# A change to a kernel

A Trainium2 kernel in raw Bass. Each change is traced through the code before it is run; then its result is given, and at the end why.

## The inputs

From the reference program:

~~~python
kernel_name = 'mk_hybrid_d2_jaxref_r8_23c462'
~~~

The reference program's inputs, by name, type and shape:

~~~text
L0_attn_a_x: float32 [8, 512, 128]
L0_attn_a_Wq: float32 [128, 64]
L0_attn_a_Wk: float32 [128, 64]
L0_attn_a_Wv: float32 [128, 128]
L0_attn_a_Wgk1: float32 [128, 16]
L0_attn_a_Wgk2: float32 [16, 64]
L0_attn_a_bgk2: float32 [64]
L0_attn_a_Wg: float32 [128, 128]
L0_attn_a_gnw: float32 [8]
L0_attn_a_Wo: float32 [128, 128]
L0_attn_b_q_w: float32 [128, 128]
L0_attn_b_q_b: float32 [128]
L0_attn_b_k_w: float32 [128, 128]
L0_attn_b_k_b: float32 [128]
L0_attn_b_v_w: float32 [128, 128]
L0_attn_b_v_b: float32 [128]
L0_attn_b_out_w: float32 [128, 128]
L0_attn_b_out_b: float32 [128]
L0_attn_b_proj: float32 [32, 8]
L0_attn_b_gamma: float32 [128]
L0_attn_b_beta: float32 [128]
L0_ffn_W1: float32 [512, 128]
L0_ffn_W2: float32 [128, 512]
L0_ffn_ln_g: float32 [128]
L0_ffn_ln_b: float32 [128]
L0_ffn_router_W: float32 [64, 128]
L0_ffn_router_b: float32 [64]
L0_ffn_raw_U: float32 [64, 128]
L0_ffn_raw_V: float32 [64, 128]
L0_ffn_gamma: float32 [1, 1, 128]
L1_attn_a_Wq: float32 [256, 128]
L1_attn_a_Wk: float32 [256, 128]
L1_attn_a_Wv: float32 [1024, 128]
L1_attn_a_Wo: float32 [128, 1024]
L1_attn_b_norm_w: float32 [128]
L1_attn_b_in_proj_w: float32 [772, 128]
L1_attn_b_conv_w: float32 [512, 4]
L1_attn_b_conv_b: float32 [512]
L1_attn_b_dt_bias: float32 [4]
L1_attn_b_A_log: float32 [4]
L1_attn_b_D: float32 [4]
L1_attn_b_gnorm_w: float32 [256]
L1_attn_b_out_proj_w: float32 [128, 256]
L1_ffn_wq: float32 [128, 128]
L1_ffn_wk: float32 [128, 128]
L1_ffn_wv: float32 [128, 128]
L1_ffn_wo: float32 [128, 128]
L1_ffn_w_router: float32 [128, 8]
L1_ffn_wg: float32 [8, 128, 384]
L1_ffn_wu: float32 [8, 128, 384]
L1_ffn_wd: float32 [8, 384, 128]
L1_ffn_g1: float32 [128]
L1_ffn_g2: float32 [128]
~~~

## The kernel

This version passes the check below. Parts that the changes do not touch are left out, as marked.

~~~python
from contextlib import ExitStack
import concourse.bass as bass
from concourse import mybir
import numpy as np
F32 = mybir.dt.float32
BF16 = mybir.dt.bfloat16
ALU = mybir.AluOpType
ACT = mybir.ActivationFunctionType
AX = mybir.AxisListType.X
P = 128
SEQS, SEQ_LEN, DIM = 8, 512, 128
TILES = SEQ_LEN // P
HEADS = 16
STAGES = "gla ffn favor ffn taylor moe ssd moe"
class Steps:
    def __init__(self, eng, sem, s, per):
        self.eng, self.sem, self.s, self.per, self.n = eng, sem, s, per, 0
    def __call__(self, ins):
        ins.then_inc(self.sem, 1)
        self.n += 1
        self.eng.wait_ge(self.sem, self.s * self.per + self.n)
    def end(self):
        assert self.n == self.per, (self.n, self.per)
# ... lines 24 to 145 left out
class Norm:
    def __init__(self, nc, ctx, k, name, eps, rms=False):
        sb = lambda n, shape: ctx.enter_context(nc.sbuf_tensor(f"{name}_{n}", shape, F32))
        sem = lambda n: k.semaphore(ctx, f"{name}_{n}")
# ... lines 150 to 152 left out
        self.dve_step, self.act_step = sem("dve_step"), sem("act_step")
        self.var_ready, self.guess_ready, self.rows_ready = sem("var_ready"), sem("guess_ready"), sem("rows_ready")
    def stats(self, dve, s, rows):
        nc, per = self.nc, 7 if self.rms else 5
        self.step = Steps(dve, self.dve_step, s, per)
        for t in range(TILES):
            last = nc.vector.bn_stats(self.stats_[:, t, :], rows(t))
# ... lines 160 to 169 left out
    def first_guess(self, act, s):
        nc = self.nc
        act.wait_ge(self.var_ready, s + 1)
        nc.scalar.activation(self.guess[:, :], self.mean_var[:, :, 1], ACT.Ln, bias=self.k.const(self.eps)).then_inc(self.act_step, 1)
        act.wait_ge(self.act_step, s + 1)
        nc.scalar.activation(self.guess[:, :], self.guess[:, :], ACT.Exp, scale=-0.5).then_inc(self.guess_ready, 1)
    def scale(self, dve, s, out, rows):
        nc, step = self.nc, self.step
        dve.wait_ge(self.guess_ready, s + 1)
        step(refine_rsqrt(nc, step, self.rstd[:, :], self.mean_var[:, :, 1], self.eps, self.guess[:, :], self.tmp[:, :]))
        for t in range(TILES):
            if self.rms:
                last = nc.vector.tensor_scalar(out(t), rows(t), self.rstd[:, t:t + 1], None, ALU.mult)
            else:
                last = nc.vector.tensor_scalar(out(t), rows(t), self.mean_var[:, t, 0:1], self.rstd[:, t:t + 1],
                                               ALU.subtract, ALU.mult)
        last.then_inc(self.rows_ready, 1)
        step.end()
def transpose_tiles(nc, pe, bank, rows, ident):
    for t in range(TILES):
        r = rows(t)
        last = nc.tensor.transpose(bank[:, t * P:(t + 1) * P], r, ident)
    return last
class InputNorm:
    def __init__(self, nc, ctx, k, name, eps, second_eps=None):
        sb = lambda n, shape: ctx.enter_context(nc.sbuf_tensor(f"{name}_{n}", shape, F32))
        sem = lambda n: k.semaphore(ctx, f"{name}_{n}")
        self.nc, self.k, self.eps = nc, k, [eps] + [second_eps] * (second_eps is not None)
        self.rows = SEQS * TILES
        self.phases = slice(0, TILES), slice(TILES, self.rows)
        self.row_stats, self.mean_var = sb("stats", [P, self.rows, 6]), sb("mean_var", [P, self.rows, 2])
        self.var = sb("var", [P, self.rows])
        self.guess, self.tmp = sb("guess", [P, self.rows]), sb("tmp", [P, self.rows])
        self.rstd = [sb(f"rstd{n}", [P, self.rows]) for n in range(len(self.eps))]
# ... lines 204 to 206 left out
    def statistics(self, dve, phase):
        nc = self.nc
        if phase == 0:
            self.step = Steps(dve, self.vector_step, 0, 0)
        step, ready = self.step, phase * len(self.eps)
        rows = self.phases[phase]
        for at in range(rows.start, rows.stop, TILES):
# ... lines 214 to 216 left out
        for t in range(rows.start, rows.stop):
            last = nc.vector.bn_aggr(self.mean_var[:, t, :], self.row_stats[:, t, :])
        step(last)
        var, guess, tmp = self.var[:, rows], self.guess[:, rows], self.tmp[:, rows]
        rstd = [r[:, rows] for r in self.rstd]
        nc.vector.tensor_copy(var, self.mean_var[:, rows, 1]).then_inc(self.var_ready, 1)
# ... lines 223 to 232 left out
    def first_guesses(self, act, phase):
        nc, rows = self.nc, self.phases[phase]
        for n, eps in enumerate(self.eps):
            ready = phase * len(self.eps) + n + 1
            act.wait_ge(self.var_ready, ready)
            nc.scalar.activation(self.guess[:, rows], self.var[:, rows], ACT.Ln, bias=self.k.const(eps)).then_inc(self.scalar_step, 1)
            act.wait_ge(self.scalar_step, ready)
            nc.scalar.activation(self.guess[:, rows], self.guess[:, rows], ACT.Exp, scale=-0.5).then_inc(self.guess_ready, 1)
    def scale(self, s, out, n=0, signal=None):
        for t in range(TILES):
            row = bass.ds(s * TILES + t, 1)
            last = self.nc.vector.tensor_scalar(out(t), self.k.x[:, row, :], self.mean_var[:, row, 0], self.rstd[n][:, row],
                                                ALU.subtract, ALU.mult)
        last.then_inc(signal or self.rows_ready[n], 1)
def gla_stage(nc, k, n_stage):
    with ExitStack() as ctx:
        sb = lambda name, shape: ctx.enter_context(nc.sbuf_tensor("gla_" + name, shape, F32))
        sem = lambda name: k.semaphore(ctx, "gla_" + name)
# ... lines 251 to 259 left out
        dve_step, act_step, gate_step, out_taken = (sem(n) for n in ("dve_step", "act_step", "gate_step", "out_taken"))
# ... lines 261 to 267 left out
        po, pg, pm, py = p_tile[0]
        pxT, pz = p_tile[1][0:2]
        w = k.w
        with nc.Block() as block:
            @block.vector
            def _(dve):
                k.await_parameters(dve, "gla")
                outer.statistics(dve, 0)
                def log_decay(s):
                    dve.wait_ge(zlog_ready, s + 1)
                    nc.vector.scalar_tensor_tensor(gate_log[:, :], gate[:, :], 0.0, gate_log[:, :], ALU.min,
                                                   ALU.subtract).then_inc(zmin_ready, 1)
                def sequence(s, more):
                    step = Steps(dve, dve_step, s, 2)
# ... lines 282 to 302 left out
                    step.end()
# ... lines 304 to 311 left out
            def _(act):
# ... lines 313 to 321 left out
                def decays(s):
                    step = Steps(act, gate_step, s, 3)
# ... lines 324 to 327 left out
                    step(nc.scalar.activation(gate_abs[:, :], gate_abs[:, :], ACT.Exp, scale=-1.0))
                    nc.scalar.activation(gate_log[:, :], gate_abs[:, :], ACT.Ln, bias=k.const(1.0)[0:64, :]).then_inc(zlog_ready, 1)
                    act.wait_ge(zmin_ready, s + 1)
                    nc.scalar.activation(decay[:, :], gate_log[:, :], ACT.Exp, scale=1 / 16).then_inc(decay_ready, 1)
                    step.end()
                def sequence(s, more):
                    step = Steps(act, act_step, s, 2)
# ... lines 335 to 344 left out
                    step(nc.scalar.activation(olog[:, :], pm[:, :], ACT.Ln, bias=k.const(1e-5)))
                    nc.scalar.activation(orstd[:, :], olog[:, :], ACT.Exp, scale=-0.5).then_inc(orstd_ready, 1)
# ... lines 347 to 353 left out
                    step.end()
# ... lines 355 to 411 left out
def ffn_stage(nc, k, n_stage):
    NB = 64
    LOG1P = log1p_series()
    with ExitStack() as ctx:
        sb = lambda name, shape: ctx.enter_context(nc.sbuf_tensor(f"ffn{n_stage}_{name}", shape, F32))
        sem = lambda name: k.semaphore(ctx, f"ffn{n_stage}_{name}")
# ... lines 418 to 428 left out
        chain_step, dve_step, act_step, out_taken = (sem(n) for n in ("chain_step", "dve_step", "act_step", "out_taken"))
# ... lines 430 to 435 left out
        pxT, pyT, pr, pz, ph0, ph1, plat, py = k.banks
        latent = plat[:, 0:TILES * NB].rearrange("p (t n) -> p t n", n=NB)
        router_out = pr[:, 0:TILES * NB].rearrange("p (t n) -> p t n", n=NB)
        with nc.Block() as block:
            @block.vector
            def _(dve):
                k.await_parameters(dve, "ffn")
                step = Steps(dve, norms_ready, 0, 0)
# ... lines 444 to 454 left out
                def route(s):
                    step = Steps(dve, chain_step, s, 16)
# ... lines 457 to 476 left out
                    step.end()
                def sequence(s, more):
                    step = Steps(dve, dve_step, s, 5)
# ... lines 480 to 483 left out
                    step(nc.vector.reciprocal(factor[:, :], factor[:, :]))
# ... lines 485 to 495 left out
                    step.end()
# ... lines 497 to 504 left out
            def _(act):
# ... lines 506 to 511 left out
                nc.scalar.activation(inv_norms[:, :], norms[:, :], ACT.Ln).then_inc(unit_ready, 1)
                act.wait_ge(unit_ready, 3)
                nc.scalar.activation(inv_norms[:, :], inv_norms[:, :], ACT.Exp, scale=-0.5).then_inc(inv_guess, 1)
# ... lines 515 to 520 left out
                def exp_and_gelu(s):
                    step = Steps(act, act_step, s, 1)
# ... lines 523 to 525 left out
                    nc.scalar.activation(u[:, :, :], u[:, :, :], ACT.Exp, scale=-1.0).then_inc(u_ready, 1)
                    step.end()
# ... lines 528 to 592 left out
def favor_stage(nc, k, n_stage):
# ... lines 594 to 598 left out
    with ExitStack() as ctx:
        sb = lambda name, shape: ctx.enter_context(nc.sbuf_tensor("favor_" + name, shape, F32))
        sem = lambda name: k.semaphore(ctx, "favor_" + name)
# ... lines 602 to 615 left out
        dve_step, set_up, pool_set_up, xin_ready = sem("dve_step"), sem("set_up"), sem("pool_set_up"), sem("xin_ready")
# ... lines 617 to 622 left out
        p_sum, p_add, p_t = k.banks[0:2], k.banks[2], k.banks[3]
        p_feat = k.banks[4:8]
        p_qk, p_v = (p_add, p_t), p_add
        p_den, p_out = p_sum, p_sum[0]
        def by_tile(ap):
            return ap.rearrange("p (a e c) -> p a e c", a=2, c=GROUP * VW)[:, :, 0:4:3, :]
        with nc.Block() as block:
            @block.gpsimd
            def _(pool):
                nc.gpsimd.memset(vals[:, :, :], 0.0).then_inc(pool_set_up, 1)
                nc.gpsimd.memset(state[:, :, :], 0.0).then_inc(set_up, 1)
                pool.wait_ge(pool_set_up, 1)
                nc.gpsimd.memset(vals[:, 0:TILES * HEADS, P - VW + D:P - VW + D + 1], 1.0).then_inc(set_up, 1)
# ... lines 636 to 646 left out
            def _(dve):
                k.await_parameters(dve, "favor")
                nc.vector.tensor_scalar(biases[:, 0, :], w("favor_q_b2"), SCALE, None, ALU.mult).then_inc(set_up, 1)
                nc.vector.tensor_scalar(biases[:, 1, :], w("favor_k_b2"), SCALE, None, ALU.mult).then_inc(set_up, 1)
                outer.statistics(dve, 0)
                dve.wait_ge(set_up, 4)
# ... lines 653 to 658 left out
                def sequence(s, more):
                    step = Steps(dve, dve_step, s, 8)
                    for c in range(TILES):
# ... lines 662 to 668 left out
                        if c < TILES - 1:
# ... lines 670 to 673 left out
                            rows = added[:, :, :].rearrange("p (a e) v -> p a e v", e=2)
                            if c == 0:
                                nc.vector.tensor_copy(by_tile(state[:, 1, :]), rows).then_inc(state_ready, 1)
                            else:
                                dve.wait_ge(state_ready, s * (TILES - 1) + c)
                                nc.vector.tensor_tensor(by_tile(state[:, (c + 1) % 2, :]), by_tile(state[:, c % 2, :]), rows, ALU.add).then_inc(state_ready, 1)
                        if c == 1 and more:
                            outer.scale(s + 1, lambda t: xn[:, t, :])
                    for n in range(2):
                        dve.wait_ge(den_done, s * 2 + n + 1)
                        step(nc.vector.reciprocal(inv_den[:, n, :], p_den[n][:, :]))
# ... lines 685 to 702 left out
                    step.end()
# ... lines 704 to 711 left out
            def _(act):
# ... lines 713 to 715 left out
                act.wait_ge(set_up, 4)
# ... lines 717 to 719 left out
                def queries_and_keys(s):
                    for n in range(4):
                        out, bank = (q, kk)[n // 2], p_qk[n % 2]
                        act.wait_ge(qk_done, s * 4 + n + 1)
                        for rows, func in ((slice(0, 64), ACT.Identity), (slice(64, P), ACT.Square)):
                            nc.scalar.activation(out[rows, n % 2, :], bank[rows, :], func, scale=SCALE,
                                                 bias=biases[rows, n // 2, n % 2:n % 2 + 1]).then_inc(qk_ready, 1)
                def features(s):
                    for n in range(UNITS):
                        act.wait_ge(feat_done, s * UNITS + n + 1)
                        bank = p_feat[n % 4][:, :]
                        exp = lambda out, bias: nc.scalar.activation(out, bank, ACT.Exp, bias=bias)
# ... lines 732 to 745 left out
                def sequence(s, more):
                    if more:
                        turn_rows(s + 1)
                    for n in range(2):
                        act.wait_ge(sum_done, (s + 1) * TILES)
                        nc.scalar.copy(attn[:, n, :], p_sum[n][:, :]).then_inc(sum_ready, 1)
# ... lines 752 to 759 left out
            def _(pe):
                k.await_parameters(pe, "favor")
                mm = nc.tensor.matmul
                pe.wait_ge(set_up, 4)
# ... lines 764 to 792 left out
                def sequence(s, more):
# ... lines 794 to 798 left out
                                pe.wait_ge(feat_ready, (s + 1) * UNITS)
                                pe.wait_ge(own_ready, (s * TILES + g + 1) * 2)
                            else:
                                pe.wait_ge(weight_ready, (s * TILES + c - 1) * TILES + g + 1)
                            mm(p_feat[g][:, :], kf[:, g, tokens], qf_own[:, g * GROUP:(g + 1) * GROUP, tokens],
                               start=True, stop=True).then_inc(score_done, 1)
                    def add_chunk(c):
                        if c == 0:
                            pe.wait_ge(v_ready, s + 1)
                        else:
                            pe.wait_ge(state_ready, s * (TILES - 1) + c)
                        for g in range(TILES):
                            n = c * HEADS + g * GROUP
                            last = mm(p_add[:, g * GROUP * VW:(g + 1) * GROUP * VW], kf_tok[:, c, g * P:(g + 1) * P],
                                      vals[:, n:n + GROUP, P - VW:P], start=True, stop=True)
                        last.then_inc(added_done, 1)
                    def sums(c):
                        tokens = slice(c * P, (c + 1) * P)
                        if c > 0:
                            pe.wait_ge(state_ready, s * (TILES - 1) + c)
                            for g in range(TILES):
                                mm(p_sum[g // 2][:, tokens], state[:, c % 2, g * P:(g + 1) * P], qf[:, g, tokens],
                                   start=False, stop=True, skip_group_check=True)
                        else:
                            pe.wait_ge(out_read, s + 1)
                        for h in range(HEADS):
                            g, r = h // GROUP, h % GROUP
                            if r == 0:
                                pe.wait_ge(weight_ready, (s * TILES + c) * TILES + g + 1)
                            at = (c * HEADS + h) * P + P - VW - h % PER * VW
                            first = c == 0 and h % PER == 0
                            last = mm(p_sum[h // PER][:, tokens], flat[:, at:at + P], weights[:, c % 2, g, r * P:(r + 1) * P],
                                      start=first, stop=first, skip_group_check=not first)
                        last.then_inc(sum_done, 1)
                    scores(0)
                    for c in range(TILES):
                        if c < TILES - 1:
                            add_chunk(c)
                            scores(c + 1)
                        elif more:
                            turn_rows(s + 1)
                        sums(c)
                    if more:
                        project_qk(s + 1)
                    for n in range(2):
                        pe.wait_ge(sum_ready, s * 2 + n + 1)
                        mm(p_den[n][:, :], w("favor_den"), attn[:, n, :], start=True, stop=True).then_inc(den_done, 1)
                    if more:
                        project_v(s + 1)
                        features(s + 1, 0, 5)
                    pe.wait_ge(attn_ready, (s + 1) * 2)
                    for t in range(TILES):
                        for n in range(2):
                            last = mm(p_out[:, t * P:(t + 1) * P], attn[:, n, t * P:(t + 1) * P], w("favor_out_rows")[:, n * P:(n + 1) * P],
                                      start=(n == 0), stop=(n == 1))
                    last.then_inc(out_done, 1)
                    if more:
                        features(s + 1, 5, UNITS)
                turn_rows(0)
                project_qk(0)
                project_v(0)
                features(0, 0, UNITS)
                with pe.Fori(0, SEQS - 1) as s:
                    sequence(s, True)
                sequence(SEQS - 1, False)
def taylor_stage(nc, k, n_stage):
    D = 64
    C = 32.0 ** -0.5
    PAIRS = HEADS // 2
    BUFFERS = 3
    UNITS = 1 + 4 + 2 * TILES
    BY_KEYS = [(0, 0), (1, 0), (2, 0), (1, 384)]
    USED, FLAT = (512, 512, 256), (0, 512, 1024)
    with ExitStack() as ctx:
        sb = lambda name, shape: ctx.enter_context(nc.sbuf_tensor("taylor_" + name, shape, F32))
        sem = lambda name: k.semaphore(ctx, "taylor_" + name)
        w = k.w
        outer = InputNorm(nc, ctx, k, "taylor_outer", 1e-5)
        xin, xinT = sb("xin", [P, TILES, P]), sb("xinT", [P, 512])
        qs, q_own, ks = sb("q", [P, 2, 512]), sb("q_own", [P, HEADS, 512]), sb("k", [P, 2, 512])
# ... lines 879 to 885 stand in the diff
        p_score, p_sum, p_out = k.banks[0:3], k.banks[3:7], k.banks[7]
        p_unit = p_score
        low, high = slice(0, D), slice(D, 2 * D)
        def values_of(tile, half):
            pairs = vals[:, tile, half * 8:half * 8 + 8, :].rearrange("p (r e) (c d) -> p r (e c) d", e=2, c=2)
            return pairs[:, :, 0:4:3, :]
        with nc.Block() as block:
            @block.gpsimd
            def _(pool):
                nc.gpsimd.memset(vals[:, :, :, :], 1.0).then_inc(set_up, 1)
            @block.vector
            def _(dve):
# ... lines 898 to 904 stand in the diff
                            part = weights[:, h % BUFFERS, FLAT[b]:FLAT[b] + USED[b]]
                            nc.vector.scalar_tensor_tensor(part, part, 0.5, w("taylor_causal")[:, FLAT[b]:FLAT[b] + USED[b]], ALU.add,
                                                           ALU.mult).then_inc(weight_ready, 1)
# ... lines 908 to 918 stand in the diff
                            normalise(h // 2 - 1)
                        if h == HEADS // 2 and more:
                            outer.scale(s + 1, lambda t: xin[:, t, :])
                    normalise(PAIRS - 1)
                    dve.wait_ge(out_done, (s + 1) * PAIRS)
                    xs = k.x[:, bass.ds(s * TILES, TILES), :]
                    step(nc.vector.tensor_tensor(xs, xs, p_out[:, :].rearrange("p (t d) -> p t d", d=P), ALU.add))
                    carry_wait(nc, k.spare).then_inc(out_taken, 1)
                    step.end()
                outer.scale(0, lambda t: xin[:, t, :])
                outer.statistics(dve, 1)
                carry_wait(nc, k.spare).then_inc(out_taken, 1)
                with dve.Fori(0, SEQS - 1) as s:
                    sequence(s, True)
                sequence(SEQS - 1, False)
            @block.scalar
            def _(act):
                k.await_parameters(act, "taylor")
                nc.scalar.preload_act_table_set("natural_log_exp_and_others")
                outer.first_guesses(act, 0)
                act.wait_ge(set_up, 1)
                def take(s, first, last):
                    for n in range(first, last):
                        act.wait_ge(unit_done, s * UNITS + n + 1)
                        bank = p_unit[n % 3]
                        if n == 0:
                            ins = nc.scalar.copy(xinT[:, :], bank[:, :])
                        elif n <= 2:
                            ins = nc.scalar.copy(qs[:, n - 1, :], bank[:, :])
                        elif n <= 4:
                            ins = nc.scalar.copy(ks[:, n - 3, :], bank[:, :])
                        else:
                            ins = nc.scalar.copy(values_of((n - 5) // 2, (n - 5) % 2), bank[:, :].rearrange("p (r e d) -> p r e d", e=2, d=D))
                        ins.then_inc(unit_taken, 1)
                def own(s, h):
                    if h == 0:
                        act.wait_ge(unit_taken, s * UNITS + 3)
# ... lines 956 to 961 stand in the diff
                            act.wait_ge(y_ready, (s * PAIRS + n - 1) * 2)
# ... lines 963 to 968 stand in the diff
                        for b in range(3):
                            act.wait_ge(score_done, (s * HEADS + h) * 3 + b + 1)
                            nc.scalar.activation(weights[:, h % BUFFERS, FLAT[b]:FLAT[b] + USED[b]], p_score[b][:, 0:USED[b]], ACT.Square,
                                                 bias=k.const(4.0 / 32.0 ** 0.5), scale=C).then_inc(square_ready, 1)
                        if h + 3 < HEADS:
                            own(s, h + 3)
                        if h >= 2:
                            denominators(h - 2)
                    if more:
                        take(s + 1, 0, 3)
                    denominators(HEADS - 2)
                    denominators(HEADS - 1)
                    if more:
                        take(s + 1, 3, 5)
# ... lines 983 to 988 stand in the diff
                for h in range(3):
                    own(0, h)
                take(0, 5, UNITS)
                with act.Fori(0, SEQS - 1) as s:
                    sequence(s, True)
                sequence(SEQS - 1, False)
            @block.tensor
            def _(pe):
                k.await_parameters(pe, "taylor")
                mm = nc.tensor.matmul
                def fill(s, first, last):
                    for n in range(first, last):
                        bank = p_unit[n % 3]
                        if n >= 3:
                            pe.wait_ge(unit_taken, s * UNITS + n - 2)
                        if n == 0:
                            pe.wait_ge(outer.rows_ready[0], s + 1)
                            ins = transpose_tiles(nc, pe, bank, lambda t: xin[:, t, :], w("ident"))
                        elif n <= 4:
                            if n == 1:
                                pe.wait_ge(unit_taken, s * UNITS + 1)
                            weight = w(("taylor_wq", "taylor_wk")[(n - 1) // 2])[:, (n - 1) % 2 * P:((n - 1) % 2 + 1) * P]
                            ins = mm(bank[:, :], weight, xinT[:, :], start=True, stop=True)
                        else:
                            t, half = (n - 5) // 2, (n - 5) % 2
                            ins = mm(bank[:, :], xinT[:, t * P:(t + 1) * P], w("taylor_wv")[:, half * 512:(half + 1) * 512], start=True, stop=True)
                        ins.then_inc(unit_done, 1)
                def sequence(s, more):
                    def scores(h):
                        if h == 0:
                            pe.wait_ge(unit_taken, (s + 1) * UNITS)
                        pe.wait_ge(own_ready, s * HEADS + h + 1)
                        for b in range(3):
                            if h > 0:
                                pe.wait_ge(square_ready, (s * HEADS + h - 1) * 3 + b + 1)
                            for j in range(TILES):
                                if BY_KEYS[j][0] == b:
                                    c = BY_KEYS[j][1]
                                    last = mm(p_score[b][:, c:c + 512 - j * P], ks[:, h // 8, j * P:(j + 1) * P], q_own[:, h, j * P:512],
                                              start=True, stop=True)
                            last.then_inc(score_done, 1)
                    def sums(h):
                        if h >= 4:
                            pe.wait_ge(y_ready, (s * PAIRS + h // 2 - 1) * 2)
                        for j in range(TILES):
                            b, c = BY_KEYS[j]
                            pe.wait_ge(weight_ready, (s * HEADS + h) * 3 + b + 1)
                            last = mm(p_sum[h % 4][:, j * P:512], vals[:, j, h, :], weights[:, h % BUFFERS, FLAT[b] + c:FLAT[b] + c + 512 - j * P],
                                      start=(j == 0), stop=(j == 0), skip_group_check=(j > 0))
                        last.then_inc(sum_done, 1)
                    def output(n):
                        if n == 0:
                            pe.wait_ge(out_taken, s + 1)
                        pe.wait_ge(y_ready, (s * PAIRS + n + 1) * 2)
                        for t in range(TILES):
                            first = n == 0 and t == 0
                            last = mm(p_out[:, t * P:(t + 1) * P], y[:, n % 2, t * P:(t + 1) * P], w("taylor_wo")[:, n * P:(n + 1) * P],
                                      start=first, stop=first, skip_group_check=not first)
                        last.then_inc(out_done, 1)
                    scores(0)
                    scores(1)
                    for h in range(HEADS - 1):
                        if h + 2 < HEADS:
                            scores(h + 2)
                        sums(h)
                        if h >= 4 and h % 2 == 0:
                            output(h // 2 - 2)
                    if more:
                        pe.wait_ge(square_ready, (s + 1) * HEADS * 3)
                        fill(s + 1, 0, 3)
                    sums(HEADS - 1)
                    if more:
                        fill(s + 1, 3, 5)
                    output(PAIRS - 2)
                    if more:
                        fill(s + 1, 5, UNITS)
                    output(PAIRS - 1)
                fill(0, 0, UNITS)
                with pe.Fori(0, SEQS - 1) as s:
                    sequence(s, True)
                sequence(SEQS - 1, False)
def moe_stage(nc, k, n_stage):
    D, VW = 8, 16
    PER = P // VW
    PAIRS = HEADS // 2
# ... lines 1074 to 1081 left out
    with ExitStack() as ctx:
        sb = lambda name, shape, dt=F32: ctx.enter_context(nc.sbuf_tensor(f"moe{n_stage}_{name}", shape, dt))
        sem = lambda name: k.semaphore(ctx, f"moe{n_stage}_{name}")
# ... lines 1085 to 1093 left out
        q_stack, k_stack = sb("q_stack", [P, HEADS, 512], BF16), sb("k_stack", [P, PAIRS, 512], BF16)
        stacker = sb("stacker", [P, PAIRS, 6, P], BF16)
# ... lines 1096 to 1107 left out
        dve_step, rotate_step, split_step, set_up, pool_set_up = (sem(n) for n in ("dve_step", "rotate_step", "split_step", "set_up", "pool_set_up"))
# ... lines 1109 to 1118 left out
        p_row, p_score, p_sum, p_t = k.banks[0:2], k.banks[2:5], k.banks[5:7], k.banks[7]
# ... lines 1120 to 1123 left out
        with nc.Block() as block:
            @block.gpsimd
            def _(pool):
                nc.gpsimd.memset(vals[:, :, :], 0.0).then_inc(pool_set_up, 1)
                nc.gpsimd.memset(turned_max[:, :, :], 0.0).then_inc(set_up, 1)
                pool.wait_ge(pool_set_up, 1)
                nc.gpsimd.memset(vals[:, 0:TILES * HEADS, P - VW + D:P - VW + D + 1], 1.0).then_inc(set_up, 1)
            @block.vector
            def _(dve):
                k.await_parameters(dve, "moe")
                nc.vector.tensor_copy(pick[:, :].rearrange("p (r m) -> p r m", m=P), w("attn_pick").unsqueeze(2).broadcast_to([P, GROUP, P])).then_inc(set_up, 1)
                nc.vector.tensor_copy(future[:, :], w("future")).then_inc(set_up, 1)
                nc.vector.tensor_copy(ident[:, :], w("ident")).then_inc(set_up, 1)
                outer.statistics(dve, 0)
                def rotate(s, n):
                    step = Steps(dve, rotate_step, s * 2 + n, 2)
# ... lines 1140 to 1146 left out
                    step.end()
# ... lines 1148 to 1151 left out
                def split(s, n):
                    step = Steps(dve, split_step, s * 2 + n, 3)
                    rest, parts = qk[:, n, :], (q_parts, k_parts)[n]
                    step(nc.vector.tensor_copy(parts[:, 0, :], rest))
                    step(nc.vector.tensor_tensor(rest, rest, parts[:, 0, :], ALU.subtract))
                    step(nc.vector.tensor_copy(parts[:, 1, :], rest))
                    nc.vector.tensor_tensor(parts[:, 2, :], rest, parts[:, 1, :], ALU.subtract).then_inc(part_ready, 1)
                    step.end()
                def query_stacks(s, n):
                    dve.wait_ge(stack_done, (s * PAIRS + n) * 2 + 2)
# ... lines 1162 to 1164 left out
                def sequence(s, more):
                    step = Steps(dve, dve_step, s, HEADS // GROUP + 2 + 13)
                    def row_max(h):
# ... lines 1168 to 1175 left out
                        if h % GROUP == GROUP - 1:
# ... lines 1177 to 1180 left out
                            nc.vector.tensor_tensor(low, biggest[:, :, heads], high, ALU.subtract).then_inc(split_ready, 1)
# ... lines 1182 to 1186 left out
                    for n in range(2):
                        dve.wait_ge(den_done, s * 2 + n + 1)
                        step(nc.vector.reciprocal(inv_den[:, n, :], p_den[n][:, :]))
# ... lines 1190 to 1204 left out
                    nc.vector.tensor_tensor(hrT_parts[:, 1, :], hrT[:, :], hrT_parts[:, 0, :], ALU.subtract).then_inc(low_ready, 1)
# ... lines 1206 to 1219 left out
                    nc.vector.tensor_tensor(e_top[:, :, :], top[:, :, :], largest, ALU.subtract).then_inc(top_ready, 1)
                    dve.wait_ge(e_ready, s + 1)
                    step(nc.vector.reduce_sum(e_sum[:, :], e_top[:, :, :], AX))
                    step(nc.vector.reciprocal(e_sum[:, :], e_sum[:, :]))
                    step(nc.vector.tensor_tensor(e_top[:, :, 0:2], e_top[:, :, 0:2], e_sum[:, :].unsqueeze(2).broadcast_to([P, TILES, 2]), ALU.mult))
                    step(nc.vector.tensor_tensor(e_sum[:, :], e_top[:, :, 0], e_top[:, :, 1], ALU.add))
                    step(nc.vector.reciprocal(e_sum[:, :], e_sum[:, :]))
# ... lines 1227 to 1265 left out
                    step.end()
# ... lines 1267 to 1273 left out
                for n in range(PAIRS):
# ... lines 1275 to 1279 left out
            def _(act):
                k.await_parameters(act, "moe")
                nc.scalar.preload_act_table_set("natural_log_exp_and_others")
                for n in range(PAIRS):
                    nc.scalar.activation(stacker[:, n, :, :], w("attn_stack").rearrange("p (j m) -> p j m", m=P), ACT.Identity,
                                         scale=w("attn_of_pair")[:, n:n + 1], bias=k.const(0.0)).then_inc(set_up, 1)
# ... lines 1286 to 1289 left out
                def key_stack(s, n):
                    act.wait_ge(stack_done, (s * PAIRS + n) * 2 + 1)
                    nc.scalar.copy(k_stack[:, n, :], p_stack[0][:, :]).then_inc(k_stack_ready, 1)
                def sequence(s, more):
# ... lines 1294 to 1297 left out
                    def take_sums(n):
                        act.wait_ge(sum_done, s * HEADS + (n + 1) * PER)
                        nc.scalar.copy(attn[:, n, :], p_sum[n][:, :]).then_inc(sum_ready, 1)
                    turn(0)
                    for h in range(HEADS):
                        if h >= 2:
                            act.wait_ge(sum_done, s * HEADS + h - 1)
                        for bank in range(3):
                            act.wait_ge(score_done, (s * HEADS + h) * 3 + bank + 1)
                            nc.scalar.activation(weights[:, h % 2, FLAT[bank]:FLAT[bank] + USED[bank]], p_score[bank][:, 0:USED[bank]],
                                                 ACT.Exp, scale=SCALE).then_inc(weight_ready, 1)
# ... lines 1309 to 1320 left out
                    nc.scalar.activation(e_top[:, :, :], e_top[:, :, :], ACT.Exp).then_inc(e_ready, 1)
# ... lines 1322 to 1332 left out
                for n in range(PAIRS):
# ... lines 1334 to 1338 left out
            def _(pe):
                k.await_parameters(pe, "moe")
                mm = nc.tensor.matmul
                pe.wait_ge(set_up, 5 + PAIRS)
# ... lines 1343 to 1352 left out
                def stacks(s, n):
                    if n == 0:
                        pe.wait_ge(part_ready, s * 2 + 2)
                    else:
                        pe.wait_ge(k_stack_ready, s * PAIRS + n)
# ... lines 1358 to 1362 left out
                def sequence(s, more):
                    def query_rows(h, parts=range(3)):
                        if h == 0:
                            pe.wait_ge(q_stack_ready, (s + 1) * HEADS)
                            pe.wait_ge(k_stack_ready, (s + 1) * PAIRS)
# ... lines 1368 to 1404 left out
                    def sums(h):
                        flat = vals[:, :, :].rearrange("p n v -> p (n v)")
                        for j in range(TILES):
# ... lines 1408 to 1410 left out
                            last = mm(p_sum[h // PER][:, j * P:512], flat[:, at:at + P], weights[:, h % 2, FLAT[bank] + c:FLAT[bank] + c + 512 - j * P],
# ... lines 1412 to 1492 left out
                for n in range(PAIRS):
# ... lines 1494 to 1497 left out
def ssd_stage(nc, k, n_stage):
    H, HD, INNER = 4, 64, 256
    LOG1P = log1p_series()
    with ExitStack() as ctx:
        sb = lambda name, shape: ctx.enter_context(nc.sbuf_tensor("ssd_" + name, shape, F32))
        sem = lambda name: k.semaphore(ctx, "ssd_" + name)
# ... lines 1504 to 1518 left out
        dve_step, conv_step, dt_step, act_step, set_up = (sem(n) for n in ("dve_step", "conv_step", "dt_step", "act_step", "set_up"))
# ... lines 1520 to 1525 left out
        off_done, add_done, diag_done, state_ready, y_ready, ynT_done, ynT_ready, out_done, out_taken, xin_ready = (
            sem(n) for n in ("off_done", "add_done", "diag_done", "state_ready", "y_ready", "ynT_done", "ynT_ready", "out_done", "out_taken", "xin_ready"))
# ... lines 1528 to 1530 left out
        with nc.Block() as block:
            @block.vector
            def _(dve):
                k.await_parameters(dve, "ssd")
                nc.vector.memset(padded[:, :, 0:3], 0.0).then_inc(set_up, 1)
                outer.statistics(dve, 0)
                def steps_of_time(s):
                    step = Steps(dve, dt_step, s, 11)
# ... lines 1539 to 1548 left out
                    step.end()
                def convolve(s, m):
                    step = Steps(dve, conv_step, s * 4 + m, 2)
# ... lines 1552 to 1559 left out
                    step.end()
                def sequence(s, more):
                    step = Steps(dve, dve_step, s, 22)
# ... lines 1563 to 1571 left out
                            last = nc.vector.tensor_scalar(after_da[:, b, h, :], w("after"), da[:, c, h:h + 1], None, ALU.mult)
# ... lines 1573 to 1584 left out
                    def back(c):
# ... lines 1586 to 1604 left out
                        nc.vector.tensor_tensor(yc, skip[:, b, :], zs[:, c, :], ALU.mult).then_inc(y_ready, 1)
                        if c < TILES - 1:
                            dve.wait_ge(state_ready, s * (TILES - 1) + c + 1)
                        dve.wait_ge(y_ready, s * TILES + c + 1)
# ... lines 1609 to 1625 left out
                    step.end()
# ... lines 1627 to 1636 left out
            def _(act):
                k.await_parameters(act, "ssd")
                nc.scalar.preload_act_table_set("natural_log_exp_and_others")
                act.wait_ge(set_up, 1)
                nc.scalar.activation(a_rate[:, :], w("ssd_a_log"), ACT.Exp).then_inc(set_up, 1)
                act.wait_ge(set_up, 2)
# ... lines 1643 to 1651 left out
                def exp_of_time(s):
                    step = Steps(act, act_step, s, 1)
                    act.wait_ge(raw_ready, s + 1)
                    step(nc.scalar.activation(u[:, :, :], raw[:, :, :], ACT.Abs))
                    nc.scalar.activation(u[:, :, :], u[:, :, :], ACT.Exp, scale=-1.0).then_inc(u_ready, 1)
                    step.end()
# ... lines 1658 to 1665 left out
                def sequence(s, more):
# ... lines 1667 to 1669 left out
                    for c in range(TILES):
                        b = c % 2
                        if c >= 2:
                            act.wait_ge(y_ready, s * TILES + c - 1)
# ... lines 1674 to 1676 left out
                        nc.scalar.activation(decays[:, b, :], p_small[:, 0:3 * H], ACT.Exp).then_inc(decays_ready, 1)
                        act.wait_ge(seg_done, s * TILES + c + 1)
                        nc.scalar.activation(seg[:, b, :, :], p_seg[:, :].rearrange("p (h i) -> p h i", i=P), ACT.Exp).then_inc(seg_ready, 1)
# ... lines 1680 to 1690 left out
                    if more:
                        act.wait_ge(y_ready, (s + 1) * TILES)
# ... lines 1693 to 1705 left out
            def _(pe):
# ... lines 1707 to 1726 left out
                def sequence(s, more):
# ... lines 1728 to 1755 left out
                    def back(c):
                        tokens = slice(c * P, (c + 1) * P)
                        if c > 0:
                            pe.wait_ge(state_ready, s * (TILES - 1) + c)
                            pe.wait_ge(y_ready, s * TILES + c)
# ... lines 1761 to 1808 left out
def program(nc, x_dram, w_dram, out_dram, places, groups, width):
    k = Kit(nc)
    with ExitStack() as ctx:
# ... lines 1812 to 1815 left out
        k.banks = [ctx.enter_context(nc.psum_tensor(f"bank{n}", [P, 512], F32)) for n in range(8)]
# ... lines 1817 to 1827 left out
        def w(name):
            at, rows, cols = places[name]
            group = next(g for g, (a, z) in groups.items() if a <= at < z)
            at -= groups[group][0]
            return held[group][0:rows, at:at + cols]
# ... lines 1833 to 1876 left out
        with ExitStack() as once:
# ... lines 1878 to 1881 left out
            with nc.Block() as block:
# ... lines 1883 to 1896 left out
                def _(dve):
                    for n, c in enumerate(chunks):
                        dve.wait_ge(chunk_loaded[n], 16)
                        dve.wait_ge(high_ready, n + 1)
                        nc.vector.tensor_tensor(k.expert_parts[:, 1, c], whole[:, c], k.expert_parts[:, 0, c], ALU.subtract).then_inc(low_ready, 1)
# ... lines 1902 to 1913 left out
def kernel(**inputs):
# ... lines 1915 to 1920 left out
    for name, (at, rows, cols) in places.items():
        packed[:rows, at:at + cols] = blocks[name]
# ... lines 1923 to 1929 left out
~~~

## The check

Each version is built for the chip and then run in the instruction-level simulator with its race detector on. The run must end, and the outputs must be finite and agree with the reference within bounds. A version can fail by a data race, a semaphore race, a deadlock, NaN or inf, wrong values, a read of memory that it has not written, or a refusal by the build. The simulator fills memory that was never written with NaN and refuses most reads of bytes that still belong to an earlier tile.

## Change 1, to the kernel above

~~~diff
--- before.py
+++ after.py
@@ -879,7 +879,8 @@
         vals = sb("vals", [P, TILES, HEADS, 2 * D])
         weights = sb("weights", [P, BUFFERS, 1280])
         den, y = sb("den", [P, 2, 512]), sb("y", [P, 2, 512])
-        dve_step, set_up = sem("dve_step"), sem("set_up")
+        inv, residue = sb("inv", [P, 2, 512]), sb("residue", [P, 512])
+        dve_step, act_step, set_up, inv_ready = (sem(n) for n in ("dve_step", "act_step", "set_up", "inv_ready"))
         unit_done, unit_taken, own_ready = sem("unit_done"), sem("unit_taken"), sem("own_ready")
         score_done, square_ready, weight_ready, sum_done, den_ready, y_ready, out_done, out_taken = (
             sem(n) for n in ("score_done", "square_ready", "weight_ready", "sum_done", "den_ready", "y_ready", "out_done", "out_taken"))
@@ -898,7 +899,7 @@
                 k.await_parameters(dve, "taylor")
                 outer.statistics(dve, 0)
                 def sequence(s, more):
-                    step = Steps(dve, dve_step, s, PAIRS + 1)
+                    step = Steps(dve, dve_step, s, 2 * PAIRS + 1)
                     def weigh(h):
                         for b in range(3):
                             dve.wait_ge(square_ready, (s * HEADS + h) * 3 + b + 1)
@@ -908,11 +909,12 @@
                     def normalise(n):
                         if n >= 2:
                             dve.wait_ge(out_done, s * PAIRS + n - 1)
-                        dve.wait_ge(den_ready, (s * PAIRS + n + 1) * 2)
-                        step(nc.vector.reciprocal(den[:, n % 2, :], den[:, n % 2, :]))
+                        dve.wait_ge(inv_ready, s * PAIRS + n + 1)
+                        step(nc.vector.tensor_tensor(residue[:, :], den[:, n % 2, :], inv[:, n % 2, :], ALU.mult))
+                        step(nc.vector.scalar_tensor_tensor(residue[:, :], residue[:, :], 2.0, inv[:, n % 2, :], ALU.subtract, ALU.mult))
                         for e, rows in enumerate((low, high)):
-                            nc.vector.tensor_tensor(y[rows, n % 2, :], p_sum[(2 * n + e) % 4][rows, :], den[rows, n % 2, :],
-                                                    ALU.mult).then_inc(y_ready, 1)
+                            nc.vector.scalar_tensor_tensor(y[rows, n % 2, :], p_sum[(2 * n + e) % 4][rows, :], -1.0, residue[rows, :],
+                                                           ALU.mult, ALU.mult).then_inc(y_ready, 1)
                     for h in range(HEADS):
                         weigh(h)
                         if h % 2 == 1 and h >= 3:
@@ -956,6 +958,7 @@
                     nc.scalar.activation(q_own[:, h, :], qs[:, h // 8, :], ACT.Identity, scale=w("taylor_own")[:, h % 8:h % 8 + 1],
                                          bias=k.const(0.0)).then_inc(own_ready, 1)
                 def sequence(s, more):
+                    step = Steps(act, act_step, s, PAIRS)
                     def denominators(h):
                         n = h // 2
                         if n >= 2:
@@ -963,6 +966,10 @@
                         act.wait_ge(sum_done, s * HEADS + h + 1)
                         to, of = ((low, high), (high, low))[h % 2]
                         nc.scalar.activation(den[to, n % 2, :], p_sum[h % 4][of, :], ACT.Identity, bias=k.const(1e-12)[of, :]).then_inc(den_ready, 1)
+                        if h % 2 == 1:
+                            act.wait_ge(den_ready, (s * PAIRS + n + 1) * 2)
+                            step(nc.scalar.activation(inv[:, n % 2, :], den[:, n % 2, :], ACT.Ln))
+                            nc.scalar.activation(inv[:, n % 2, :], inv[:, n % 2, :], ACT.Exp, scale=-1.0).then_inc(inv_ready, 1)
                     for h in range(HEADS):
                         if h >= BUFFERS:
                             act.wait_ge(sum_done, s * HEADS + h - BUFFERS + 1)
@@ -983,6 +990,7 @@
                         for h in range(3):
                             own(s + 1, h)
                         take(s + 1, 5, UNITS)
+                    step.end()
                 take(0, 0, 3)
                 outer.first_guesses(act, 1)
                 take(0, 3, 5)
~~~

### Trace

1. The diff, hunk by hunk.
 - Hunk 1 adds SBUF tensors `inv` [P,2,512] and `residue` [P,512], and semaphores `act_step` and `inv_ready`.
 - Hunk 2 changes the Vector `Steps` count from `PAIRS + 1` (9) to `2 * PAIRS + 1` (17).
 - Hunk 3 rewrites `normalise`. The `den_ready` wait becomes an `inv_ready` wait, the reciprocal becomes two operations into `residue`, and the `y` writes become `scalar_tensor_tensor` on `p_sum` and `residue`.
 - Hunk 4 creates a ScalarE `Steps` on `act_step` with 8 per sequence.
 - Hunk 5 makes every odd head compute `inv` by Ln and then Exp, and increment `inv_ready`.
 - Hunk 6 adds `step.end()` to the ScalarE sequence.

2. Space. `inv` takes 2*512*4 = 4096 bytes per partition and `residue` takes 2048, so growth is 6 KiB. The persistent parameters and part of the tensors are left out, so no total can be formed. The two extra semaphores likewise join a set whose allocation is not fully printed. Neither growth gives a refusal by itself.

3. Step counts. `normalise` runs at h = 3, 5, ..., 15 (n = 0..6) and once more as `normalise(PAIRS - 1)`. That is 8 calls of 2 steps, plus the final residual add, giving 17. ScalarE calls `denominators` for heads 0..13 in the loop and 14, 15 after it; 8 of these are odd, so 8 steps match `PAIRS`. Both `end()` assertions hold, for `more` true and false alike. With s = 6 the last `act_step` wait in the loop is 6*8+8 = 56, and the unrolled sequence 7 starts at 57.

4. Arithmetic. With d the denominator and r = exp(-ln d), the first operation gives `residue` = d*r. The second gives (d*r - 2)*r, since `log_decay` uses the same order, in0 op0 scalar, op1 in1. The `y` operation gives (p_sum * -1) * residue = p_sum * r * (2 - d*r). This is one Newton step towards 1/d, and the signs cancel. A relative error near 1e-4 in r becomes about 1e-8.

5. Could Ln see zero or a negative number? `weigh` forms (square + 0.5) times the causal mask, and the denominator sums these through the ones in `vals`. Each query keeps its own token, so d is at least about 0.5. Ln is finite, and Exp(-ln d) is a moderate number. The set `natural_log_exp_and_others` is preloaded; the Trainium skill's ScalarE page says it holds both exp and ln, so the pair runs from one set.

6. Is every `inv` row written before it is read? `den[to]` is `low` for even heads and `high` for odd heads. For n = 0, heads 0 and 1 raise `den_ready` to 2, and `act.wait_ge(den_ready, (s * PAIRS + n + 1) * 2)` waits for 2. For n = 7 in sequence 0 it waits for 16 after the sixteenth increment. Ln then covers all 128 partitions, `step` waits for its completion, and Exp rewrites in place and raises `inv_ready`. No partition is left unwritten.

7. The removed Vector wait on `den_ready`. `inv_ready` at s*8+n+1 comes from an Exp that runs after ScalarE itself waited on both `den` writes. The Vector read of `den` is therefore still ordered behind them.

8. Reuse of `inv` and `den` slots. Pair n = 2 writes slot 0, last read by Vector for pair 0. The retained wait `(s * PAIRS + n - 1) * 2` demands `y_ready` 2 for n = 2. Both pair-0 `y` writes follow the awaited steps that read `den` and `inv`, so those reads are over. For pair 7 the wait is 12, covering pairs 0 to 5, which is the slot needed.

9. Across sequences, pairs 0 and 1 have no `y_ready` wait. ScalarE waits on `sum_done` for the new sequence. The tensor queue raised that only after `output(PAIRS - 1)` of the previous sequence, which waited for `(s * PAIRS + 8) * 2`. All earlier `y` writes, and with them all `inv` reads, precede the new Ln.

10. `residue` has one slot. Could pair n+1 overwrite it while pair n's `y` writes still read it? `inv_ready` for n+1 does not wait on `y` of n: `sums(2n+3)` only waits up to pair n-1. At h = 15, `normalise(6)` is followed directly by `normalise(7)`. Both the readers and the next writer are Vector instructions over the same columns, with no semaphore between them.

11. The direction matters in step 10: it is an earlier read followed by a later write. The Trainium skill's TensorE page makes the Vector queue strict FIFO; the VectorE page warns that the drain does not make a following read safe and that an unheld instruction may start earlier. That warning concerns reading a result too soon. Here the earlier instruction's reads enter the pipe first, and the next write leaves the same pipe after its own reads. Both true read-after-write pairs, into the second `residue` operation and into `y`, have `step` waits. This stays the least guarded place.

12. Within pair n, both `y` writes read `residue` without rewriting it, and target disjoint rows. `y` slot reuse keeps `out_done` at s*8+n-1.

13. Operand legality. The `y` operation has one PSUM input and one SBUF input, both starting at partition 0 or 64. The two `residue` operations read SBUF from partition 0. All are fp32.

14. Banks and deadlock. Vector reads of `p_sum[2n % 4]` and its neighbour still come after both ScalarE reads of them, and TensorE rewrites them only after `y_ready`. ScalarE's new waits are on its own earlier increments, so no cycle is added: at h = 3 it produces pair 0, which Vector awaits after `weigh(3)`.

15. Weighing. Counts, signs, slots and banks close. The riskiest new access is the rewrite of single-slot `residue`; it is closed by Vector queue order for a read followed by a write, with `step(...)` covering the dependent reads. Unprinted space totals are a lesser risk. The forecast is a pass.

Verdict before the run: it passes the check (chance of passing: 83 in 100).

### Result

The version failed with a data race.

~~~text
RaceCondition: Single-core race (core 0)
WRITE(taylor_residue) without proper synchronization with prior op READ(taylor_residue) which is DVE instruction #1740, but this WRITE is only synchronized with DVE instructions through #1739.
Prior Instruction I-3527 : DVE TensorScalarPtr wait:S[taylor_dve_step]>=R[DVE_tmp_3524] out=[dt.float32@taylor_y_set:[[1024, 64], [1, 512]]] in=[dt.float32@bank3_set:[[512, 64], [1, 512]], -1, dt.float32@taylor_residue_set:[[512, 64], [1, 512]]] op0=AluOpType.mult reverse0=False op1=AluOpType.mult reverse1=False apply_transpose=False is_tensor_scalar_addr=False is_scalar_tensor_tensor=True is_tensor_tensor_scan=False negate_second_output=False  update:S[taylor_y_ready]++1
Current Instruction I-3564 : DVE TensorTensor wait:S[taylor_inv_ready]>=R[DVE_tmp_3561] out=[dt.float32@taylor_residue_set:[[512, 128], [1, 512]]] in=[dt.float32@taylor_den_set+512:[[1024, 128], [1, 512]], dt.float32@taylor_inv_set+512:[[1024, 128], [1, 512]]] op=AluOpType.mult  update:S[taylor_dve_step]++1
~~~

## Trying a fix

Step 10. `taylor_residue`'s READ is DVE #1740, I-3527, the even pair's `y` write from `bank3_set`; the WRITE is I-3564, the odd pair's first `residue` product, synchronized only through #1739. A repair must await `y_ready` there, covering both `y` writes; Vector queue order is insufficient.

~~~diff
--- before.py
+++ after.py
@@ -910,4 +910,6 @@
                         if n >= 2:
                             dve.wait_ge(out_done, s * PAIRS + n - 1)
+                        if n >= 1:
+                            dve.wait_ge(y_ready, (s * PAIRS + n) * 2)
                         dve.wait_ge(inv_ready, s * PAIRS + n + 1)
                         step(nc.vector.tensor_tensor(residue[:, :], den[:, n % 2, :], inv[:, n % 2, :], ALU.mult))
~~~

For pair n the new wait counts the two `y_ready` increments of every earlier pair, all issued before it on Vector, so it cannot deadlock. Pair 0 of a later sequence is already behind the final `out_done` wait, which TensorE raises after all `y_ready` counts. No step count or space changes. The `inv` and `den` slots are ordered through `y_ready`. What remains is accuracy and a race hidden in left-out lines, both unlikely. Chance of passing: 92 in 100.

The patched version passed the check.

The run confirms that the wait on `y_ready` orders both `residue` reads before the next product; the patched version was not run on a chip. It cures the fault and keeps the whole change. The wait is not the only repair, as "must await" had it: two slots of `residue` would also do (not run), as `inv_ready` of pair n+2 already follows `y_ready` of pair n, for 2 KiB more per partition.

## Why change 1 failed

The deciding rule comes from the message: a write after a read, both on Vector, needs a wait or an explicit drain that covers the read's completion. Before the change the factor was `den[:, n % 2, :]`, in two slots. ScalarE refilled a slot only behind a `y_ready` wait, its own or, for pairs 0 and 1, the one in `output(PAIRS - 1)` of the sequence before.

On a chip, only the checker likely objects (not run). By the Trainium skill's VectorE model of held instructions, the `high` operation starts in another quadrant than its neighbours. It is held, and so is the next Vector instruction starting at partition 0, so the reads finish first. That is a model without a vendor document.

The trace in hindsight. Step 10 reached the exact pair and rightly found "no semaphore between them". Step 11 then closed it with "the next write leaves the same pipe after its own reads". That took FIFO order as enough for the race detector, and no printed line shows the detector accepting it. The held-instruction rule, which does bear on the chip, was not used.

Before the run, the code showed `step` waiting after each `residue` write, but the `y` reads updating only `y_ready`, on which Vector had no wait. Step 15 repeats the false closure. The recounts in steps 3, 6, 8 and 9 hold.

To carry over. When a change adds a scratch tensor whose slot successive passes reuse on one engine, check that a semaphore path, direct or through another engine, leads from the last reads of the slot to its next write, or that an explicit drain stands between them. Under this race detector, queue order alone does not order the pair.
